# A change to a kernel

A Trainium2 kernel in raw Bass. Each change is traced through the code before it is run; then its result is given, and at the end why.

## The inputs

From the reference program:

~~~python
kernel_name = 'mk_conv_preact_d4_conv_nhwc768_r4_c496a2'
~~~

The reference program's inputs, by name, type and shape:

~~~text
x: float32 [16, 14, 14, 192]
L0_conv_Wx: float32 [576, 192]
L0_conv_bx: float32 [576]
L0_conv_Wh: float32 [576, 192]
L0_conv_bh: float32 [576]
L0_conv_Wp: float32 [192, 192]
L1_conv_qkv_w: float32 [192, 576]
L1_conv_qkv_b: float32 [576]
L1_conv_proj_w: float32 [192, 192]
L1_conv_proj_b: float32 [192]
L1_conv_rel_pos_h: float32 [31, 16]
L1_conv_rel_pos_w: float32 [31, 16]
L2_conv_gate_w: float32 [8, 192]
L2_conv_fc1_w: float32 [8, 512, 192]
L2_conv_fc1_b: float32 [8, 512]
L2_conv_fc2_w: float32 [8, 192, 512]
L2_conv_fc2_b: float32 [8, 192]
L2_conv_w1_w: float32 [512, 192]
L2_conv_w1_b: float32 [512]
L2_conv_w3_w: float32 [512, 192]
L2_conv_w3_b: float32 [512]
L2_conv_w2_w: float32 [192, 512]
L2_conv_w2_b: float32 [192]
L3_conv_qkv_w: float32 [576, 192]
L3_conv_qkv_b: float32 [576]
L3_conv_proj_w: float32 [192, 192]
L3_conv_proj_b: float32 [192]
L3_conv_rel_pos_h: float32 [27, 16]
L3_conv_rel_pos_w: float32 [27, 16]
~~~

## The kernel

This version passes the check below. Parts that the changes do not touch are left out, as marked.

~~~python
import numpy as np
import concourse.bass as bass
from concourse import mybir
from contextlib import ExitStack
f32, f32r = mybir.dt.float32, mybir.dt.float32r
bf16, fp16 = mybir.dt.bfloat16, mybir.dt.float16
ALU = mybir.AluOpType
ACT = mybir.ActivationFunctionType
AXIS = mybir.AxisListType
B, H, W, C = 16, 14, 14, 192
T = H * W
N = B * T
CP, CB = 96, 2
HEADS, HD = 12, 16
PAIRS = HEADS // 2
G, GC = 32, C // 32
E, F = 8, 512
FB = F // 128
TB = 2 * T
NT = N // TB
TH = T // 2
HSCALE = 2048.0
EPS = 1e-5
NEG = -3.0e38
class Scope:
    def __init__(self, nc, tag):
        self.nc, self.tag, self.stack, self.sems = nc, tag, ExitStack(), []
    def __enter__(self):
        self.stack.__enter__()
        return self
    def __exit__(self, *e):
        if self.sems:
            self.nc.clear_and_free_semaphores(self.sems)
            self.nc.all_engine_barrier()
        return self.stack.__exit__(*e)
    def sb(self, name, shape, dt=f32):
        return self.stack.enter_context(self.nc.sbuf_tensor(f"{self.tag}_{name}", shape, dt))
    def ps(self, name, banks=1):
        return self.stack.enter_context(self.nc.psum_tensor(f"{self.tag}_{name}", [128, banks, 512], f32))
# ... lines 40 to 143 stand in the diff
    eng.tensor_tensor(low, whole, high.bitcast(f32), ALU.subtract).then_inc(low_ready, 1)
def product3(pe, out, wh, wl, xh, xl, start=True, stop=True, blocks=CB):
    terms = [(w, x, k) for k in range(blocks) for w, x in ((wh, xh), (wl, xh), (wh, xl))]
# ... lines 147 to 153 stand in the diff
        wl = s.sb("wl", [CP, CB, 6, 128], f32r)
        bx, bh, bias, bias_s = s.sb("bx", [128, 6]), s.sb("bh", [128, 6]), s.sb("bias", [128, 6]), s.sb("bias_s", [128, 6])
        whole = s.sb("whole", [128, 2, TB])
# ... lines 157 to 162 stand in the diff
        p0, r1, p1, r2, p2 = s.sem("p0"), s.sem("r1"), s.sem("p1"), s.sem("r2"), s.sem("p2")
        def view(x):
            return x.rearrange("p (b t) -> p t b", b=2)
# ... lines 166 to 178 stand in the diff
                            pe.wait_ge(moved, i - 3)
                        product3(pe, ps[:, i % 4, :TB], lambda k: wh[:, k, j, :], lambda k: wl[:, k, j, :],
                                 lambda k: xh[:, k, n * TB:(n + 1) * TB],
# ... lines 182 to 187 stand in the diff
                        i, g = n * 6 + j, n * 4 + j
                        act.wait_ge(summed, i + 1)
                        if j < 4:
                            if g >= 2:
                                act.wait_ge(p2, g - 1)
                            act.activation(whole[:, g % 2, :], ps[:, i % 4, :TB], ACT.Identity, scale=HSCALE,
                                           bias=bias_s[:, j:j + 1]).then_inc(moved, 1)
                        else:
                            act.activation(cand_in[:, :, j - 4, 2 * n:2 * n + 2], view(ps[:, i % 4, :TB]), ACT.Identity,
                                           bias=bias[:, j:j + 1]).then_inc(moved, 1)
# ... lines 198 to 209 stand in the diff
                        dst = [gates_in[:, :, p, j, 2 * n:2 * n + 2] for p in range(3)]
# ... lines 211 to 213 left out
                        dve.tensor_tensor(view(rest[:, g % 2, :]), view(whole[:, g % 2, :]), dst[0], ALU.subtract).then_inc(r1, 1)
# ... lines 215 to 217 left out
                        dve.tensor_tensor(dst[2], view(rest[:, g % 2, :]), dst[1], ALU.subtract).then_inc(p2, 1)
                dve.wait_ge(p2, NT * 4)
def gru(nc, gates_in, cand_in, state, wh_dram, bhn_dram, ident_dram):
    STEPS = 14
    with Scope(nc, "gru") as s:
# ... lines 223 to 227 left out
        largest, scale, unscale = s.sb("largest", [128, 1]), s.sb("scale", [128, 1]), s.sb("unscale", [128, 1])
# ... lines 229 to 237 left out
        loaded, prep, weights_ready = s.sem("loaded"), s.sem("prep"), s.sem("weights_ready")
        most_ready, most_turned, all_ready, spread, scale_ready = (
# ... lines 240 to 250 left out
            def _(sp):
                sp.dma_start(w[:, :, :, :, :], wh_dram).then_inc(loaded, 16)
                sp.dma_start(ident32[:, :], ident_dram).then_inc(loaded, 16)
                sp.dma_start(bhn[:, :], bhn_dram).then_inc(loaded, 16)
# ... lines 255 to 368 left out
            def _(act):
                with act.Fori(0, T // STEPS) as it:
                    for u in range(STEPS):
                        t, b = it * STEPS + u, u % 2
                        act.wait_ge(r_summed, t + 1)
                        act.activation(tr[:, b, :], ps_r[:, b, :2 * B], ACT.Tanh, scale=unscale[:, 0:1]).then_inc(tr_ready, 1)
                        act.wait_ge(z_summed, t + 1)
                        act.activation(tz[:, b, :], ps_z[:, b, :2 * B], ACT.Tanh, scale=unscale[:, 0:1]).then_inc(tz_ready, 1)
                        act.wait_ge(cand_ready, t + 1)
                        act.activation(tn[:, b, :], cand[:, b, :], ACT.Tanh).then_inc(tn_ready, 1)
def gru_out(nc, state, wp_dram, x_sb, x_dram):
    with Scope(nc, "go") as s:
        w = s.sb("w", [128, 2, CB, CP])
        ps = s.ps("ps", 4)
        loaded, summed, added, stored = s.sem("loaded"), s.sem("summed"), s.sem("added"), s.sem("stored")
        with nc.Block() as block:
            @block.sync
            def _(sp):
                sp.dma_start(w[:, 0, :, :], wp_dram[0:128]).then_inc(loaded, 16)
                sp.dma_start(w[0:64, 1, :, :], wp_dram[128:192]).then_inc(loaded, 16)
                for n in range(NT):
                    sp.wait_ge(added, 2 * n + 2)
                    sp.dma_start(x_dram[:, :, n * TB:(n + 1) * TB], x_sb[:, :, n * TB:(n + 1) * TB]).then_inc(stored, 16)
                sp.wait_ge(stored, 16 * NT)
            @block.tensor
            def _(pe):
                pe.wait_ge(loaded, 32)
                for n in range(NT):
                    for m in range(CB):
                        i = 2 * n + m
                        if i >= 4:
                            pe.wait_ge(added, i - 3)
                        for k, rows in ((0, 128), (1, 64)):
                            last = pe.matmul(ps[:CP, i % 4, :TB], w[:rows, k, m, :],
                                             state[:rows, 1:T + 1, k, 2 * n:2 * n + 2].rearrange("p t b -> p b t"),
                                             start=k == 0, stop=k == 1)
                        last.then_inc(summed, 1)
            @block.vector
            def _(dve):
                for n in range(NT):
                    for m in range(CB):
                        i = 2 * n + m
                        dve.wait_ge(summed, i + 1)
                        x = x_sb[:, m, n * TB:(n + 1) * TB]
                        dve.scalar_tensor_tensor(x, ps[:CP, i % 4, :TB], 1.0 / HSCALE, x, ALU.mult, ALU.add).then_inc(added, 1)
# ... lines 414 to 432 stand in the diff
    with Scope(nc, tag) as s:
        qk = s.sb("qk", [128, N], f32r)
        q = [s.sb("q_a", [128, N], f32r), s.sb("q_b", [128, N], f32r)]
        k = [s.sb("k_a", [128, N], f32r), s.sb("k_b", [128, N], f32r)]
        rel = s.sb("rel", [128, N], f32r)
# ... lines 438 to 445 stand in the diff
        hx = s.sb("hx", [128, 2, TB], f32r)
        mx = s.sb("mx", [128, 2, 4])
        mt = s.sb("mt", [128, 2, 64])
        p32, ph, pl = s.sb("p32", [128, 2, 2, TB]), s.sb("ph", [128, 3, 2, TB], f32r), s.sb("pl", [128, 2, 2, TB], f32r)
        o = s.sb("o", [33, 2, 2, TB])
        sel = s.sb("sel", [128, T])
        ps = s.ps("ps", 8)
        S_BANK, ITEM_BANK, T_BANK, O_BANK = 0, 2, 3, 7
# ... lines 454 to 459 stand in the diff
        vh_ready, vl_ready = s.sem("vh_ready"), s.sem("vl_ready")
        wv_in, wvh_ready, wvl_ready, v_summed, v_ready = (s.sem(n) for n in ("wv_in", "wvh_ready", "wvl_ready", "v_summed", "v_ready"))
        item_summed, item_high, item_low = s.sem("item_summed"), s.sem("item_high"), s.sem("item_low")
        qk_moved, rel_moved = ([s.sem(f"{n}_{half}_moved") for half in ("first", "second")] for n in ("qk", "rel"))
# ... lines 464 to 475 left out
        def items_of_step(i):
            first = sum(ITEMS_OF_STEP[:i])
            return list(range(first, first + ITEMS_OF_STEP[i]))
        with nc.Block() as block:
            @block.sync
            def _(sp):
# ... lines 482 to 487 left out
                def move(half, parts, moved):
                    cols = slice(half * N // 2, (half + 1) * N // 2)
# ... lines 490 to 497 stand in the diff
                sp.dma_start(sel[:, :], sel_dram).then_inc(loaded, 16)
                sp.dma_start(ident[:TH, :], ident_dram).then_inc(loaded, 16)
# ... lines 500 to 507 left out
                def body(p, last):
                    for j in range(NT):
                        sp.wait_ge(o_ready, p * B + 2 * j + 2)
                        cols = slice(j * TB, (j + 1) * TB)
# ... lines 512 to 532 left out
            @block.gpsimd
# ... lines 534 to 539 stand in the diff
                for b in range(B):
                    for head in range(2):
                        pool.tensor_copy(k[head][:, b * T:(b + 1) * T], sel[:, :]).then_inc(const_ready, 1)
                def body(p, last):
                    for b in range(B):
# ... lines 545 to 548 left out
                        pool.tensor_tensor(pl[:TH, b % 2, :, :], p32[:TH, b % 2, :, :], ph[:TH, b % 3, :, :].bitcast(f32),
                                           ALU.subtract).then_inc(pl_ready, 1)
                for_all_pairs(pool, body)
            @block.tensor
            def _(pe):
                def item(p, n):
# ... lines 555 to 561 left out
                    if n < NT:
                        cols = slice(n * TB, (n + 1) * TB)
# ... lines 564 to 618 left out
                def body(p, last):
                    for i in range(B + 4):
# ... lines 621 to 629 left out
                        if 1 <= i <= B:
# ... lines 631 to 640 stand in the diff
                            pe.wait_ge(v_ready, i - 1)
                        tok = slice(i * TH, (i + 1) * TH)
                        product3(pe, ps[:TH, V_BANK + i % 2, :C], lambda c: xh[:CP, c, tok], lambda c: xl[:CP, c, tok],
                                 lambda c: wvh[:, c, :], lambda c: wvl[:, c, :]).then_inc(v_summed, 1)
                pe.wait_ge(v_ready, 2 * B)
# ... lines 646 to 648 left out
            def _(act):
                def item(p, n):
                    act.wait_ge(item_summed, ITEMS * p + n + 1)
                    if n < NT:
                        if isinstance(p, int) and p == 0 and n >= 2:
                            act.wait_ge(item_low, n - 1)
                        act.activation(hx[:, n % 2, :], ps[:, item_bank(p, n), :TB], ACT.Copy, scale=signs[:, 0:1]).then_inc(item_high, 1)
# ... lines 656 to 660 left out
                def body(p, last):
                    for i in range(1, B + 4):
                        items = [] if last else items_of_step(i)
                        if i <= B:
                            b = i - 1
                            cols = slice(b * T, (b + 1) * T)
                            act.wait_ge(x_ready, p * B + b + 1)
                            for head in range(2):
                                r = 64 + 32 * head
                                act.activation(q[head][64:66, cols], ps[r:r + 2, O_BANK, :T], ACT.Copy).then_inc(x_copied, 1)
                        for n in items[:1]:
                            item(p + 1, n)
                        if 2 <= i <= B + 1:
# ... lines 674 to 680 left out
                            act.activation(ph[:TH, c % 3, :, :], banks, ACT.Exp).then_inc(p_ready, 1)
# ... lines 682 to 687 stand in the diff
                    item(0, n)
                for_all_pairs(act, body)
            @block.vector
            def _(dve):
                def split_w(p):
# ... lines 693 to 695 left out
                    dve.tensor_tensor(wl[:, :, :], wp, wh[:, :, :].bitcast(f32), ALU.subtract).then_inc(wl_ready, 1)
# ... lines 697 to 706 left out
                def body(p, last):
                    for i in range(B + 4):
                        items = [] if last else items_of_step(i)
                        if i < B:
# ... lines 711 to 715 left out
                            high, low = mt[:TH, :, 0:33:32], mt[:TH, :, 1:34:32]
# ... lines 717 to 724 left out
                        if i == 1:
# ... lines 726 to 729 left out
                            dve.tensor_tensor(vlo, vp, vhi.bitcast(f32), ALU.subtract).then_inc(vl_ready, 1)
                        for n in items[:1]:
                            item(p + 1, n)
                        if i >= 4:
# ... lines 734 to 737 left out
                                dve.wait_ge(o_free[j % 2], 8 * B * p + 32 * (j // 2) + 16)
# ... lines 739 to 756 stand in the diff
def rel_in(ps, bank):
    return ps[:28, bank, :448].rearrange("p (u b w) -> p u b w", u=2, b=B)
def rel_out(rel, j, low):
    part = 0 if j < 7 else 32
    n = 2 * (j % 7)
    tile = rel[low + part:low + part + 28, :].rearrange("p (b h w) -> p h b w", b=B, h=H)
    return tile[:, n:n + 2, :, :] if j < 7 else tile.rearrange("p h b w -> p w b h")[:, n:n + 2, :, :]
def project(nc, tag, products, sums, w_dram, b_dram, x_dram, y_dram):
    KC = HEADS * 32 // 128
    SLOTS = 4
    with Scope(nc, tag) as s:
        w = s.sb("w", [128, KC, CB, CP])
        bias = s.sb("bias", [CP, CB])
# ... lines 770 to 774 left out
        ps = s.ps("ps", 4)
        loaded, den_in, rec_ready, rec_stored = (s.sem(n) for n in ("loaded", "den_in", "rec_ready", "rec_stored"))
# ... lines 777 to 780 left out
        with nc.Block() as block:
            @block.sync
            def _(sp):
# ... lines 784 to 786 left out
                for n in range(NT):
                    cols = slice(n * TB, (n + 1) * TB)
# ... lines 789 to 800 left out
            def _(act):
                act.wait_ge(rec_ready, 1)
                act.dma_start(sums.rearrange("h n -> (h n)").rearrange("(p f) -> p f", p=128), rec[:, :]).then_inc(rec_stored, 16)
                for n in range(NT):
                    act.wait_ge(added, 2 * n + 2)
                    act.dma_start(y_dram[:, :, n * TB:(n + 1) * TB], y[:, n % 2, :, :]).then_inc(stored[n % 2], 16)
            @block.tensor
            def _(pe):
                pe.wait_ge(loaded, 32)
                for n in range(NT):
                    pe.wait_ge(scaled, n + 1)
                    for m in range(CB):
                        i = 2 * n + m
                        if i >= 4:
                            pe.wait_ge(added, i - 3)
                        for k in range(KC):
                            last = pe.matmul(ps[:CP, i % 4, :TB], w[:, k, m, :], hn[:, n % 2, k, :], start=k == 0, stop=k == KC - 1)
                        last.then_inc(summed, 1)
            @block.gpsimd
            def _(pool):
                for n in range(NT):
                    pool.wait_ge(slot_in[n % SLOTS], 16 * LOADS * (n // SLOTS + 1))
                    if n >= 2:
                        pool.wait_ge(summed, 2 * n - 2)
                    pool.tensor_tensor(hn[:, n % 2, :, :], hin[:, n % SLOTS, :, :], rin[:, n % SLOTS, :, :], ALU.mult).then_inc(scaled, 1)
            @block.vector
            def _(dve):
                dve.wait_ge(den_in, 16)
                dve.reciprocal(rec[:, :], den[:, :]).then_inc(rec_ready, 1)
                dve.wait_ge(loaded, 32)
                for n in range(NT):
                    dve.wait_ge(slot_in[n % SLOTS], 16 * LOADS * (n // SLOTS + 1))
                    if n >= 2:
                        dve.wait_ge(stored[n % 2], 16 * (n // 2))
                    for m in range(CB):
                        i = 2 * n + m
                        dve.wait_ge(summed, i + 1)
                        dve.scalar_tensor_tensor(y[:, n % 2, m, :], ps[:CP, i % 4, :TB], bias[:, m:m + 1], xin[:, n % SLOTS, m, :],
                                                 ALU.add, ALU.add).then_inc(added, 1)
def attention_layer(nc, tag, ins, x_in, y_out, scratch):
# ... lines 841 to 855 stand in the diff
        gh, gl = s.sb("gh", [CP, CB, E], f32r), s.sb("gl", [CP, CB, E], f32r)
        ident = s.sb("ident", [128, TH])
        first = s.sb("first", [128, E])
        by_expert = s.sb("by_expert", [E, N])
        logit, seen = s.sb("logit", [128, HALVES, E]), s.sb("seen", [128, HALVES, E])
        key, pick1, pick2 = s.sb("key", [128, HALVES, E]), s.sb("pick1", [128, HALVES, E]), s.sb("pick2", [128, HALVES, E])
# ... lines 862 to 880 stand in the diff
                             lambda k: xh[:, k, t * TB:(t + 1) * TB], lambda k: xl[:, k, t * TB:(t + 1) * TB]).then_inc(summed, 1)
# ... lines 882 to 886 left out
                for i in range(HALVES):
                    last = pe.transpose(ps[:2 * E, i // 4, (i % 4) * TH:(i % 4 + 1) * TH], wt[:TH, i, :], ident[:TH, :])
                    if i % 4 == 3:
# ... lines 890 to 895 stand in the diff
                act.wait_ge(m_diff, 1)
                act.activation(e2[:TH, :], d[:TH, :], ACT.Exp).then_inc(e2_ready, 1)
                for t in range(NT):
                    act.wait_ge(back_turned, t + 1)
                    act.activation(w_rows[:, t * TB:(t + 1) * TB], ps[:2 * E, t, :TB], ACT.Copy).then_inc(rows_ready, 1)
# ... lines 901 to 908 stand in the diff
                    ins.then_inc(chain, 1)
# ... lines 910 to 912 left out
                rank = first[:TH, :].rearrange("p (a e) -> p a e", a=1).to_broadcast([TH, HALVES, E])
                def largest(values, m, pick):
                    link(dve.tensor_reduce(m[:TH, :], values[:TH, :, :], AXIS.X, ALU.max))
                    link(dve.tensor_tensor(key[:TH, :, :], values[:TH, :, :], over(m), ALU.is_equal))
                    link(dve.tensor_tensor(key[:TH, :, :], key[:TH, :, :], rank, ALU.mult))
# ... lines 918 to 935 left out
def experts(nc, xh, xl, w_rows, w1_dram, b1_dram, w2_dram, b2_dram, pick_dram, x_sb):
    with Scope(nc, "ex") as s:
# ... lines 938 to 949 left out
        high_ready, low_ready, pick_ready = s.sem("high_ready"), s.sem("low_ready"), s.sem("pick_ready")
# ... lines 951 to 961 left out
            def _(sp):
                for e in range(E):
                    if e >= 1:
                        sp.wait_ge(low_ready, 2 * e)
                    sp.dma_start(w1[:, :, :], w1_dram[e]).then_inc(big_in, 16)
                    sp.dma_start(w2[:, :, :], w2_dram[e]).then_inc(big_in, 16)
                    if e >= 2:
                        sp.wait_ge(y_ready, 2 * NT * (e - 1))
                    for dst, src in ((b1, b1_dram), (b2, b2_dram), (pick32, pick_dram)):
                        sp.dma_start(dst[:, e % 2, :], src[e]).then_inc(small_in[e % 2], 16)
# ... lines 972 to 1055 left out
            def _(pool):
                def body(e, u, first, last):
                    for t in range(NT):
                        for m in range(CB):
                            pool.wait_ge(y_ready, (e * NT + t) * 2 + m + 1)
                            x = x_sb[:, m, t * TB:(t + 1) * TB]
                            pool.tensor_tensor(x, x, y[:, t % 2, m, :], ALU.add).then_inc(x_added, 1)
                for_all_experts(pool, body)
                pool.wait_ge(x_added, 2 * NT * E)
def shared_expert(nc, xh, xl, w13_dram, b13_dram, w2_dram, b2_dram, x_sb, y_dram):
    with Scope(nc, "sh") as s:
# ... lines 1067 to 1076 left out
        loaded, high_ready, low_ready = s.sem("loaded"), s.sem("high_ready"), s.sem("low_ready")
# ... lines 1078 to 1080 left out
        with nc.Block() as block:
            @block.sync
            def _(sp):
                for dst, src in ((w13[:, :, :, :], w13_dram), (w2[:, :, :], w2_dram), (b13[:, :, :], b13_dram), (b2[:, :], b2_dram)):
                    sp.dma_start(dst, src).then_inc(loaded, 16)
                for t in range(NT):
                    sp.wait_ge(y_ready, 2 * t + 2)
                    sp.dma_start(y_dram[:, :, t * TB:(t + 1) * TB], y[:, t % 2, :, :]).then_inc(stored[t % 2], 16)
                for slot in range(2):
                    sp.wait_ge(stored[slot], 8 * NT)
            @block.tensor
            def _(pe):
                def down(t):
                    pe.wait_ge(hh_ready, 4 * t + 4)
                    pe.wait_ge(hl_ready, 4 * t + 4)
                    for m in range(CB):
                        if t >= 1:
                            pe.wait_ge(y_ready, 2 * t + m - 1)
                        cols = slice(m * CP, (m + 1) * CP)
# ... lines 1100 to 1132 left out
            def _(dve):
# ... lines 1134 to 1146 left out
                for i in range(4 * NT + 1):
                    if i < 4 * NT:
# ... lines 1149 to 1153 left out
                        dve.scalar_tensor_tensor(h32[:, i % 2, :], ps_3[:, i % 2, :TB], b13[:, 1, i % 4:i % 4 + 1], g[:, i % 2, :],
                                                 ALU.add, ALU.mult).then_inc(h32_ready, 1)
                    if i >= 1:
# ... lines 1157 to 1159 left out
                        dve.tensor_tensor(hl[:, t % 2, f, :], h32[:, j % 2, :], hh[:, t % 2, f, :].bitcast(f32),
                                          ALU.subtract).then_inc(hl_ready, 1)
# ... lines 1162 to 1164 left out
def experts_layer(nc, ins, x_in, y_out):
    with Scope(nc, "l2") as s:
# ... lines 1167 to 1175 stand in the diff
    scratch = {n: nc.dram_tensor(n, sh, f32, kind="Internal").ap() for n, sh in
               (("x1", [CP, CB, N]), ("x2", [CP, CB, N]), ("x3", [CP, CB, N]), ("products", [HEADS, 32, N]), ("sums", [HEADS, N]))}
    if only in (None, 0):
        gru_layer(nc, ins, ins["x"], scratch["x1"] if stop_after > 0 else out)
    if stop_after >= 1 and only in (None, 1):
        attention_layer(nc, "l1", ins, ins["x"] if only else scratch["x1"], scratch["x2"] if stop_after > 1 else out, scratch)
    if stop_after >= 2 and only in (None, 2):
        experts_layer(nc, ins, ins["x"] if only else scratch["x2"], scratch["x3"] if stop_after > 2 else out)
    if stop_after >= 3 and only in (None, 3):
        attention_layer(nc, "l3", ins, ins["x"] if only else scratch["x3"], out, scratch)
def selectors():
# ... lines 1187 to 1192 left out
    signs = np.repeat(np.array([[-1, 0], [1, 1], [-HD ** -0.5, 0], [HD ** -0.5, HD ** -0.5]], np.float32), 16, 0)
    return sel, np.tile(signs, (2, 1))
def lay_out_attention(tag, wqkv, bqkv, wo, bo, rel_h, rel_w):
    o = {}
    rows = wqkv.reshape(C, 3, PAIRS, 2, HD)
    cols = [rows[:, part, :, head] for head in range(2) for part in (0, 0, 1, 1)]
# ... lines 1199 to 1260 left out
    ins = {k[3:-5]: nc.dram_tensor(k, v.shape, mybir.dt.from_np(v.dtype), kind="ExternalInput").ap() for k, v in arrays.items()}
# ... lines 1262 to 1265 left out
~~~

## The check

Each version is built for the chip and then run in the instruction-level simulator with its race detector on. The run must end, and the outputs must be finite and agree with the reference within bounds. A version can fail by a data race, a semaphore race, a deadlock, NaN or inf, wrong values, a read of memory that it has not written, or a refusal by the build. The simulator fills memory that was never written with NaN and refuses most reads of bytes that still belong to an earlier tile. The race detector takes semaphore waits and drains, with what follows from them, as order. Queue order serves between TensorE's matmuls and transposes, except in the row-tile case below; on another engine it does not order a compute instruction's write after an earlier compute instruction's read, whatever the distance. It also counts as data races, when nothing orders them, two engines on one PSUM bank and 32-partition quadrant, reads included; two matmuls from different row tiles of one tiling mode into one bank and quadrant; and two Pool instructions in which different Q7 cores both read or both write the same 16 partitions, the cores being counted from each operand's start partition. A wait on an engine's compute instruction covers its earlier compute instructions. Most reads of SBUF or PSUM bytes last written under another tensor's name are refused, padding included.

## Change 1, to the kernel above

~~~diff
--- before.py
+++ after.py
@@ -40,104 +40,97 @@
     def sem(self, name):
         self.sems.append(self.nc.alloc_semaphore(f"{self.tag}_{name}"))
         return self.sems[-1]
-def load_x(nc, tag, x_dram, x_sb):
-    with Scope(nc, tag) as s:
-        loaded = s.sem("loaded")
-        with nc.Block() as block:
-            @block.sync
-            def _(sp):
-                sp.dma_start(x_sb[:, :, :], x_dram).then_inc(loaded, 16)
-                sp.wait_ge(loaded, 16)
-def norm(nc, tag, x_sb, group_avg, xh, xl, one_row=False):
-    with Scope(nc, tag) as s:
-        stats = s.sb("stats", [CP, CB, B, 6])
-        mv = s.sb("mv", [CP, CB, B, 2])
-        dev = s.sb("dev", [CP, CB, B])
-        spread = s.sb("spread", [CP, CB, B])
-        mean_g = s.sb("mean_g", [CP, CB, B])
-        std = s.sb("std", [CP, CB, B])
-        rstd = s.sb("rstd", [CP, CB, B])
-        shift = s.sb("shift", [CP, CB, B])
-        avg = s.sb("avg", [CP, CP])
-        eps = s.sb("eps", [CP, 1])
-        xn = s.sb("xn", [CP, 4, T])
-        ps_mean, ps_var = s.ps("ps_mean"), s.ps("ps_var")
-        avg_in, chan, chan2 = s.sem("avg_in"), s.sem("chan"), s.sem("chan2")
-        mean_ready, var_ready, mean_copied = s.sem("mean_ready"), s.sem("var_ready"), s.sem("mean_copied")
-        dev_ready, dev2, spread_ready = s.sem("dev_ready"), s.sem("dev2"), s.sem("spread_ready")
-        std_ready, rstd_ready, shift_ready = s.sem("std_ready"), s.sem("rstd_ready"), s.sem("shift_ready")
-        xn_ready, xh_ready, xl_ready = s.sem("xn_ready"), s.sem("xh_ready"), s.sem("xl_ready")
-        eps_ready, row_ready = s.sem("eps_ready"), s.sem("row_ready")
-        with nc.Block() as block:
-            @block.sync
-            def _(sp):
-                sp.dma_start(avg[:, :], group_avg).then_inc(avg_in, 16)
-            @block.gpsimd
-            def _(pool):
-                if one_row:
-                    pool.memset(xh[CP:CP + 1, :, :].bitcast(f32), 1.0).then_inc(row_ready, 1)
-                    pool.memset(xl[CP:CP + 1, :, :].bitcast(f32), 0.0).then_inc(row_ready, 1)
-                    pool.wait_ge(row_ready, 2)
-            @block.vector
-            def _(dve):
-                dve.memset(eps[:, :], EPS).then_inc(eps_ready, 1)
-                for k in range(CB):
-                    for b in range(B):
-                        dve.bn_stats(stats[:, k, b, :], x_sb[:, k, b * T:(b + 1) * T]).then_inc(chan, 1)
-                dve.wait_ge(chan, CB * B)
-                for k in range(CB):
-                    for b in range(B):
-                        dve.bn_aggr(mv[:, k, b, :], stats[:, k, b, :]).then_inc(chan2, 1)
-                dve.wait_ge(mean_ready, 1)
-                dve.tensor_copy(mean_g[:, :, :].rearrange("p k b -> p (k b)"), ps_mean[:CP, 0, :CB * B]).then_inc(mean_copied, 1)
-                dve.wait_ge(mean_copied, 1)
-                dve.tensor_tensor(dev[:, :, :], mv[:, :, :, 0], mean_g[:, :, :], ALU.subtract).then_inc(dev_ready, 1)
-                dve.wait_ge(dev_ready, 1)
-                dve.tensor_tensor(spread[:, :, :], dev[:, :, :], dev[:, :, :], ALU.mult).then_inc(dev2, 1)
-                dve.wait_ge(dev2, 1)
-                dve.tensor_tensor(spread[:, :, :], spread[:, :, :], mv[:, :, :, 1], ALU.add).then_inc(spread_ready, 1)
-                dve.wait_ge(std_ready, 1)
-                dve.reciprocal(rstd[:, :, :], std[:, :, :]).then_inc(rstd_ready, 1)
-                dve.wait_ge(rstd_ready, 1)
-                dve.scalar_tensor_tensor(shift[:, :, :].rearrange("p k b -> p (k b)"), mean_g[:, :, :].rearrange("p k b -> p (k b)"), -1.0,
-                                         rstd[:, :, :].rearrange("p k b -> p (k b)"), ALU.mult, ALU.mult).then_inc(shift_ready, 1)
-                dve.wait_ge(shift_ready, 1)
-                tiles = [(k, b) for b in range(B) for k in range(CB)]
-                def low(n):
-                    k, b = tiles[n]
-                    dve.wait_ge(xh_ready, n + 1)
-                    dve.wait_ge(xn_ready, n + 1)
-                    dve.tensor_tensor(xl[:CP, k, b * T:(b + 1) * T], xn[:, n % 4, :],
-                                      xh[:CP, k, b * T:(b + 1) * T].bitcast(f32), ALU.subtract).then_inc(xl_ready, 1)
-                for n, (k, b) in enumerate(tiles):
-                    if n >= 4:
-                        dve.wait_ge(xl_ready, n - 3)
-                    dve.tensor_scalar(xn[:, n % 4, :], x_sb[:, k, b * T:(b + 1) * T], rstd[:, k, b:b + 1],
-                                      shift[:, k, b:b + 1], ALU.mult, ALU.add).then_inc(xn_ready, 1)
-                    if n >= 2:
-                        low(n - 2)
-                low(len(tiles) - 2)
-                low(len(tiles) - 1)
-                dve.wait_ge(xl_ready, len(tiles))
-            @block.tensor
-            def _(pe):
-                pe.wait_ge(avg_in, 16)
-                pe.wait_ge(chan2, CB * B)
-                pe.matmul(ps_mean[:CP, 0, :CB * B], avg[:, :], mv[:, :, :, 0], start=True, stop=True).then_inc(mean_ready, 1)
-                pe.wait_ge(spread_ready, 1)
-                pe.matmul(ps_var[:CP, 0, :CB * B], avg[:, :], spread[:, :, :], start=True, stop=True).then_inc(var_ready, 1)
-            @block.scalar
-            def _(act):
-                act.wait_ge(eps_ready, 1)
-                act.wait_ge(var_ready, 1)
-                act.activation(std[:, :, :].rearrange("p k b -> p (k b)"), ps_var[:CP, 0, :CB * B], ACT.Sqrt,
-                               bias=eps[:, :]).then_inc(std_ready, 1)
-                act.wait_ge(shift_ready, 1)
-                for b in range(B):
-                    for k in range(CB):
-                        act.activation(xh[:CP, k, b * T:(b + 1) * T], x_sb[:, k, b * T:(b + 1) * T], ACT.Identity,
-                                       scale=rstd[:, k, b:b + 1], bias=shift[:, k, b:b + 1]).then_inc(xh_ready, 1)
-                act.wait_ge(xh_ready, B * CB)
+class GroupNorm:
+    CHUNK = 4
+    def __init__(self, s, x, xh, xl, one_row=False, xn=None):
+        self.x, self.xh, self.xl, self.one_row = x, xh, xl, one_row
+        self.stats, self.mv = s.sb("stats", [CP, CB, B, 6]), s.sb("mv", [CP, CB, B, 2])
+        self.dev, self.spread, self.mean_g, self.std, self.rstd, self.shift = (
+            s.sb(n, [CP, CB, B]) for n in ("dev", "spread", "mean_g", "std", "rstd", "shift"))
+        self.avg, self.eps = s.sb("avg", [CP, CP]), s.sb("eps", [CP, 1])
+        self.xn = s.sb("xn", [CP, CB, 2, T]) if xn is None else xn
+        self.x_in, self.avg_in, self.chan, self.chan2, self.mean_ready, self.var_ready = (
+            s.sem(n) for n in ("x_in", "avg_in", "chan", "chan2", "mean_ready", "var_ready"))
+        self.mean_copied, self.dev_ready, self.dev2, self.spread_ready, self.std_ready, self.rstd_ready = (
+            s.sem(n) for n in ("mean_copied", "dev_ready", "dev2", "spread_ready", "std_ready", "rstd_ready"))
+        self.shift_ready, self.xn_ready, self.xh_ready, self.eps_ready, self.row_ready = (
+            s.sem(n) for n in ("shift_ready", "xn_ready", "xh_ready", "eps_ready", "row_ready"))
+        self.low_ready = [s.sem("low0_ready"), s.sem("low1_ready")]
+        self.x_chunk = [s.sem(f"x_chunk{n}") for n in range(B // self.CHUNK)]
+    def await_images(self, eng, count):
+        for k in range(CB):
+            eng.wait_ge(self.low_ready[k], count)
+    def load(self, sp, x_dram, group_avg):
+        sp.dma_start(self.avg[:, :], group_avg).then_inc(self.avg_in, 16)
+        for n, loaded in enumerate(self.x_chunk):
+            cols = slice(n * self.CHUNK * T, (n + 1) * self.CHUNK * T)
+            for k in range(CB):
+                sp.dma_start(self.x(k, cols), x_dram[:, k, cols]).then_inc(loaded, 16)
+    def statistics(self, dve, mean_sums):
+        dve.memset(self.eps[:, :], EPS).then_inc(self.eps_ready, 1)
+        for b in range(B):
+            if b % self.CHUNK == 0:
+                dve.wait_ge(self.x_chunk[b // self.CHUNK], 16 * CB)
+            for k in range(CB):
+                dve.bn_stats(self.stats[:, k, b, :], self.x(k, slice(b * T, (b + 1) * T))).then_inc(self.chan, 1)
+        dve.wait_ge(self.chan, CB * B)
+        for k in range(CB):
+            for b in range(B):
+                dve.bn_aggr(self.mv[:, k, b, :], self.stats[:, k, b, :]).then_inc(self.chan2, 1)
+        dve.wait_ge(self.mean_ready, 1)
+        dve.tensor_copy(self.mean_g[:, :, :].rearrange("p k b -> p (k b)"), mean_sums).then_inc(self.mean_copied, 1)
+        dve.wait_ge(self.mean_copied, 1)
+        dve.tensor_tensor(self.dev[:, :, :], self.mv[:, :, :, 0], self.mean_g[:, :, :], ALU.subtract).then_inc(self.dev_ready, 1)
+        dve.wait_ge(self.dev_ready, 1)
+        dve.tensor_tensor(self.spread[:, :, :], self.dev[:, :, :], self.dev[:, :, :], ALU.mult).then_inc(self.dev2, 1)
+        dve.wait_ge(self.dev2, 1)
+        dve.tensor_tensor(self.spread[:, :, :], self.spread[:, :, :], self.mv[:, :, :, 1], ALU.add).then_inc(self.spread_ready, 1)
+    def normalize(self, dve):
+        dve.wait_ge(self.std_ready, 1)
+        dve.reciprocal(self.rstd[:, :, :], self.std[:, :, :]).then_inc(self.rstd_ready, 1)
+        dve.wait_ge(self.rstd_ready, 1)
+        dve.scalar_tensor_tensor(self.shift[:, :, :].rearrange("p k b -> p (k b)"), self.mean_g[:, :, :].rearrange("p k b -> p (k b)"), -1.0,
+                                 self.rstd[:, :, :].rearrange("p k b -> p (k b)"), ALU.mult, ALU.mult).then_inc(self.shift_ready, 1)
+        dve.wait_ge(self.shift_ready, 1)
+        for b in range(B + 1):
+            if b < B:
+                if b >= 2:
+                    self.await_images(dve, b - 1)
+                for k in (1, 0):
+                    dve.tensor_scalar(self.xn[:, k, b % 2, :], self.x(k, slice(b * T, (b + 1) * T)), self.rstd[:, k, b:b + 1],
+                                      self.shift[:, k, b:b + 1], ALU.mult, ALU.add).then_inc(self.xn_ready, 1)
+            if b >= 1:
+                self.low(dve, b - 1, 0)
+    def low(self, eng, b, k):
+        cols = slice(b * T, (b + 1) * T)
+        eng.wait_ge(self.xh_ready, CB * b + CB)
+        eng.wait_ge(self.xn_ready, CB * b + CB)
+        eng.tensor_tensor(self.xl[:CP, k, cols], self.xn[:, k, b % 2, :], self.xh[:CP, k, cols].bitcast(f32),
+                          ALU.subtract).then_inc(self.low_ready[k], 1)
+    def gpsimd(self, pool):
+        if self.one_row:
+            pool.memset(self.xh[CP:CP + 1, :, :].bitcast(f32), 1.0).then_inc(self.row_ready, 1)
+            pool.wait_ge(self.row_ready, 1)
+            pool.memset(self.xl[CP:CP + 1, :, :].bitcast(f32), 0.0).then_inc(self.row_ready, 1)
+            pool.wait_ge(self.row_ready, 2)
+        for b in range(B):
+            self.low(pool, b, 1)
+    def tensor(self, pe, mean_sums, var_sums):
+        pe.wait_ge(self.avg_in, 16)
+        pe.wait_ge(self.chan2, CB * B)
+        pe.matmul(mean_sums, self.avg[:, :], self.mv[:, :, :, 0], start=True, stop=True).then_inc(self.mean_ready, 1)
+        pe.wait_ge(self.spread_ready, 1)
+        pe.matmul(var_sums, self.avg[:, :], self.spread[:, :, :], start=True, stop=True).then_inc(self.var_ready, 1)
+    def scalar(self, act, var_sums):
+        act.wait_ge(self.eps_ready, 1)
+        act.wait_ge(self.var_ready, 1)
+        act.activation(self.std[:, :, :].rearrange("p k b -> p (k b)"), var_sums, ACT.Sqrt, bias=self.eps[:, :]).then_inc(self.std_ready, 1)
+        act.wait_ge(self.shift_ready, 1)
+        for b in range(B):
+            for k in range(CB):
+                cols = slice(b * T, (b + 1) * T)
+                act.activation(self.xh[:CP, k, cols], self.x(k, cols), ACT.Identity, scale=self.rstd[:, k, b:b + 1],
+                               bias=self.shift[:, k, b:b + 1]).then_inc(self.xh_ready, 1)
 def split(eng, whole, high, low, high_ready, low_ready, count):
     eng.tensor_copy(high, whole).then_inc(high_ready, 1)
     eng.wait_ge(high_ready, count + 1)
@@ -147,7 +140,7 @@
     for n, (w, x, k) in enumerate(terms):
         last = pe.matmul(out, w(k), x(k), start=start and n == 0, stop=stop and n == len(terms) - 1)
     return last
-def gru_inputs(nc, xh, xl, wx_dram, bx_dram, bh_dram, gates_in, cand_in):
+def gru_inputs(nc, x_in, group_avg, x_sb, xh, xl, wx_dram, bx_dram, bh_dram, gates_in, cand_in):
     with Scope(nc, "gi") as s:
         w = s.sb("w", [CP, CB, 6, 128])
         wh = s.sb("wh", [CP, CB, 6, 128], f32r)
@@ -157,6 +150,8 @@
         rest = s.sb("rest", [128, 2, TB])
         rest2 = s.sb("rest2", [128, 2, TB])
         ps = s.ps("ps", 4)
+        mean_sums, var_sums = (s.ps(n)[:CP, 0, :CB * B] for n in ("mean_sums", "var_sums"))
+        norm = GroupNorm(s, lambda k, cols: x_sb[:, k, cols], xh, xl)
         loaded, wh_ready, wl_ready = s.sem("loaded"), s.sem("wh_ready"), s.sem("wl_ready")
         bias_ready, biass_ready = s.sem("bias_ready"), s.sem("biass_ready")
         summed, moved, cand_ready = s.sem("summed"), s.sem("moved"), s.sem("cand_ready")
@@ -166,13 +161,19 @@
         with nc.Block() as block:
             @block.sync
             def _(sp):
+                norm.load(sp, x_in, group_avg)
                 sp.dma_start(w[:, :, :, :], wx_dram).then_inc(loaded, 16)
                 sp.dma_start(bx[:, :], bx_dram).then_inc(loaded, 16)
                 sp.dma_start(bh[:, :], bh_dram).then_inc(loaded, 16)
+            @block.gpsimd
+            def _(pool):
+                norm.gpsimd(pool)
             @block.tensor
             def _(pe):
+                norm.tensor(pe, mean_sums, var_sums)
                 pe.wait_ge(wl_ready, 1)
                 for n in range(NT):
+                    norm.await_images(pe, 2 * n + 2)
                     for j in range(6):
                         i = n * 6 + j
                         if i >= 4:
@@ -182,6 +183,7 @@
                                  lambda k: xl[:, k, n * TB:(n + 1) * TB]).then_inc(summed, 1)
             @block.scalar
             def _(act):
+                norm.scalar(act, var_sums)
                 act.wait_ge(biass_ready, 1)
                 for n in range(NT):
                     for j in range(6):
@@ -198,12 +200,14 @@
                 act.wait_ge(moved, 6 * NT)
             @block.vector
             def _(dve):
+                norm.statistics(dve, mean_sums)
                 dve.wait_ge(loaded, 48)
                 split(dve, w[:, :, :, :], wh[:, :, :, :], wl[:, :, :, :], wh_ready, wl_ready, 0)
                 dve.tensor_tensor(bias[:, 0:4], bx[:, 0:4], bh[:, 0:4], ALU.add).then_inc(bias_ready, 1)
                 dve.tensor_copy(bias[:, 4:6], bx[:, 4:6]).then_inc(bias_ready, 1)
                 dve.wait_ge(bias_ready, 2)
                 dve.tensor_scalar(bias_s[:, :], bias[:, :], HSCALE, None, ALU.mult).then_inc(biass_ready, 1)
+                norm.normalize(dve)
                 for n in range(NT):
                     for j in range(4):
                         g = n * 4 + j
@@ -414,19 +418,17 @@
 def gru_layer(nc, ins, x_in, y_out):
     with Scope(nc, "l0") as s:
         x_sb = s.sb("x", [CP, CB, N])
-        load_x(nc, "l0x", x_in, x_sb)
         with Scope(nc, "l0g") as s3:
             gates_in = s3.sb("gates_in", [128, T, 3, 4, B], bf16)
             cand_in = s3.sb("cand_in", [128, T, 2, B])
             with Scope(nc, "l0n") as s2:
                 xh, xl = s2.sb("xh", [CP, CB, N], f32r), s2.sb("xl", [CP, CB, N], f32r)
-                norm(nc, "n0", x_sb, ins["group_avg"], xh, xl)
-                gru_inputs(nc, xh, xl, ins["wx"], ins["bx"], ins["bh"], gates_in, cand_in)
+                gru_inputs(nc, x_in, ins["group_avg"], x_sb, xh, xl, ins["wx"], ins["bx"], ins["bh"], gates_in, cand_in)
             with Scope(nc, "l0s") as s2:
                 state = s2.sb("state", [128, T + 1, 2, B])
                 gru(nc, gates_in, cand_in, state, ins["wh"], ins["bhn"], ins["ident128"])
                 gru_out(nc, state, ins["wp"], x_sb, y_out)
-def attention(nc, tag, xh, xl, v, wv_dram, bv_dram, w_dram, signs_dram, rel_dram, sel_dram, ident_dram, products, sums):
+def attention(nc, tag, x_in, group_avg, xh, xl, v, wv_dram, bv_dram, w_dram, signs_dram, rel_dram, sel_dram, ident_dram, products, sums):
     ITEMS = NT + H
     ITEMS_OF_STEP = [2 if i in (5, 9, 13, 16, 17) else 1 if 1 <= i <= 17 else 0 for i in range(B + 4)]
     QK_MOVES, REL_MOVES = 12 * 16, 8 * 16
@@ -438,8 +440,7 @@
         vs = s.sb("vs", [128, 2 * B, 2, 33], f32r)
         w = s.sb("w", [CP + 1, PAIRS, CB, 128])
         wh, wl = s.sb("wh", [CP + 1, CB, 128], f32r), s.sb("wl", [CP + 1, CB, 128], f32r)
-        wv, wvh, wvl = s.sb("wv", [CP, CB, C]), s.sb("wvh", [CP, CB, C], f32r), s.sb("wvl", [CP, CB, C], f32r)
-        bias_v = s.sb("bias_v", [128, C])
+        wvh, wvl = s.sb("wvh", [CP, CB, C], f32r), s.sb("wvl", [CP, CB, C], f32r)
         signs = s.sb("signs", [128, 2])
         rh, rl = s.sb("rh", [128, H + W, 28], f32r), s.sb("rl", [128, H + W, 28], f32r)
         ident = s.sb("ident", [128, TH])
@@ -454,6 +455,10 @@
         FIRST_BANKS, V_BANK = 4, 6
         def item_bank(p, n):
             return ITEM_BANK + n % FIRST_BANKS if isinstance(p, int) and p == 0 else ITEM_BANK
+        norm = GroupNorm(s, lambda block, cols: q[block][:CP, cols].bitcast(f32), xh, xl, one_row=True,
+                         xn=p32[:CP, :, :, T:])
+        wv, bias_v = p32[:CP, 0, :, :C], p32[:TH, 1, 0, :C]
+        mean_sums, var_sums = ps[:CP, 0, :CB * B], ps[:CP, 1, :CB * B]
         rw = rel[:, :(H + W) * 28].bitcast(f32).rearrange("p (n c) -> p n c", c=28)
         loaded, const_ready, zeroed, q_zero = (s.sem(n) for n in ("loaded", "const_ready", "zeroed", "q_zero"))
         rh_ready, rl_ready, wh_ready, wl_ready = (s.sem(n) for n in ("rh_ready", "rl_ready", "wh_ready", "wl_ready"))
@@ -490,8 +495,9 @@
                     for dst, at, src, first, rows in parts:
                         sp.dma_start(dst[at:at + rows, cols].bitcast(f32),
                                      src[first:first + rows, cols].bitcast(f32)).then_inc(moved[half], 16)
-                sp.dma_start(wv[:, :, :], wv_dram).then_inc(wv_in, 16)
-                sp.dma_start(bias_v[:TH, :], bv_dram).then_inc(wv_in, 16)
+                norm.load(sp, x_in, group_avg)
+                sp.dma_start(wv, wv_dram).then_inc(wv_in, 16)
+                sp.dma_start(bias_v, bv_dram).then_inc(wv_in, 16)
                 sp.dma_start(w[:, :, :, :], w_dram).then_inc(loaded, 16)
                 sp.dma_start(rw, rel_dram).then_inc(loaded, 16)
                 sp.dma_start(signs[:, :], signs_dram).then_inc(loaded, 16)
@@ -534,6 +540,9 @@
             def _(pool):
                 pool.memset(mt[:, :, :], 0.0).then_inc(zeroed, 1)
                 pool.memset(vs[:, :, :, 32:33].bitcast(f32), 1.0).then_inc(zeroed, 1)
+                pool.wait_ge(zeroed, 2)
+                norm.gpsimd(pool)
+                norm.await_images(pool, B)
                 for head in range(2):
                     pool.memset(q[head][:, :].bitcast(f32), 0.0).then_inc(q_zero, 1)
                 pool.wait_ge(loaded, 80)
@@ -631,10 +640,14 @@
                             logits_by_key(p, i - 1)
                         for n in items[1:]:
                             item(p + 1, n)
+                norm.tensor(pe, mean_sums, var_sums)
                 pe.wait_ge(zeroed, 2)
                 pe.wait_ge(rl_ready, 1)
                 pe.wait_ge(wvl_ready, 1)
+                pe.wait_ge(norm.row_ready, 2)
                 for n in range(ITEMS):
+                    if n < NT:
+                        norm.await_images(pe, 2 * n + 2)
                     item(0, n)
                     for i in values_of_item(n):
                         if i >= 2:
@@ -682,6 +695,7 @@
                             act.activation(p32[:TH, c % 2, :, :], banks, ACT.Exp).then_inc(p_ready, 1)
                         for n in items[1:]:
                             item(p + 1, n)
+                norm.scalar(act, var_sums)
                 act.wait_ge(loaded, 80)
                 act.wait_ge(rl_ready, 1)
                 for n in range(ITEMS):
@@ -739,18 +753,20 @@
                             dve.tensor_copy(o[:, j % 2, :, c % 2 * T:c % 2 * T + T], two(ps[:33, O_BANK, :TB])).then_inc(o_ready, 1)
                         for n in items[1:]:
                             item(p + 1, n)
+                norm.statistics(dve, mean_sums)
                 for slot in range(2):
                     dve.memset(o[:, slot, :, :], 0.0).then_inc(o_free[slot], 16)
                 dve.wait_ge(wv_in, 32)
-                split(dve, wv[:, :, :], wvh[:, :, :], wvl[:, :, :], wvh_ready, wvl_ready, 0)
+                split(dve, wv, wvh[:, :, :], wvl[:, :, :], wvh_ready, wvl_ready, 0)
                 dve.wait_ge(loaded, 80)
                 split_w(0)
                 split(dve, rw, rh[:, :, :], rl[:, :, :], rh_ready, rl_ready, 0)
+                norm.normalize(dve)
                 for n in range(ITEMS):
                     item(0, n)
                     for i in values_of_item(n):
                         dve.wait_ge(v_summed, i + 1)
-                        dve.tensor_tensor(v[:TH, i, :], ps[:TH, V_BANK + i % 2, :C], bias_v[:TH, :], ALU.add).then_inc(v_ready, 1)
+                        dve.tensor_tensor(v[:TH, i, :], ps[:TH, V_BANK + i % 2, :C], bias_v, ALU.add).then_inc(v_ready, 1)
                 dve.wait_ge(v_ready, 2 * B)
                 dve.wait_ge(zeroed, 2)
                 for_all_pairs(dve, body)
@@ -841,15 +857,11 @@
     with Scope(nc, tag) as s:
         xh, xl = s.sb("xh", [CP + 1, CB, N], f32r), s.sb("xl", [CP + 1, CB, N], f32r)
         v = s.sb("v", [128, 2 * B, C])
-        with Scope(nc, tag + "x") as s2:
-            x_sb = s2.sb("x", [CP, CB, N])
-            load_x(nc, tag + "ld", x_in, x_sb)
-            norm(nc, tag + "n", x_sb, ins["group_avg"], xh, xl, one_row=True)
-        attention(nc, tag + "a", xh, xl, v, ins[tag + "_wv"], ins[tag + "_bv"], ins[tag + "_wqk"], ins["signs"], ins[tag + "_rel"],
+        attention(nc, tag + "a", x_in, ins["group_avg"], xh, xl, v, ins[tag + "_wv"], ins[tag + "_bv"], ins[tag + "_wqk"], ins["signs"], ins[tag + "_rel"],
                   ins["sel"], ins["ident98"],
                   scratch["products"], scratch["sums"])
     project(nc, tag + "p", scratch["products"], scratch["sums"], ins[tag + "_wo"], ins[tag + "_bo"], x_in, y_out)
-def route(nc, xh, xl, gate_dram, first_dram, ident_dram, w_rows):
+def route(nc, x_in, group_avg, x_sb, xh, xl, gate_dram, first_dram, ident_dram, w_rows):
     HALVES = 2 * B
     with Scope(nc, "ro") as s:
         g = s.sb("g", [CP, CB, E])
@@ -862,19 +874,27 @@
         m1, m2, km, d, e2, den, w1, w2 = (s.sb(n, [128, HALVES]) for n in "m1 m2 km d e2 den w1 w2".split())
         wt = s.sb("wt", [128, HALVES, 2 * E])
         ps = s.ps("ps", 8)
+        norm = GroupNorm(s, lambda k, cols: x_sb[:, k, cols], xh, xl)
+        mean_sums, var_sums = ps[:CP, 5, :CB * B], ps[:CP, 6, :CB * B]
         loaded, gh_ready, gl_ready, summed = (s.sem(n) for n in ("loaded", "gh_ready", "gl_ready", "summed"))
         copied, turned, chain, m_diff, e2_ready = (s.sem(n) for n in ("copied", "turned", "chain", "m_diff", "e2_ready"))
         wt_ready, back_turned, rows_ready = (s.sem(n) for n in ("wt_ready", "back_turned", "rows_ready"))
         with nc.Block() as block:
             @block.sync
             def _(sp):
+                norm.load(sp, x_in, group_avg)
                 sp.dma_start(g[:, :, :], gate_dram).then_inc(loaded, 16)
                 sp.dma_start(ident[:TH, :], ident_dram).then_inc(loaded, 16)
                 sp.dma_start(first[:TH, :], first_dram).then_inc(loaded, 16)
+            @block.gpsimd
+            def _(pool):
+                norm.gpsimd(pool)
             @block.tensor
             def _(pe):
+                norm.tensor(pe, mean_sums, var_sums)
                 pe.wait_ge(gl_ready, 1)
                 for t in range(NT):
+                    norm.await_images(pe, 2 * t + 2)
                     if t >= 4:
                         pe.wait_ge(copied, t - 3)
                     product3(pe, ps[:E, t % 4, :TB], lambda k: gh[:, k, :], lambda k: gl[:, k, :],
@@ -890,6 +910,7 @@
                         last.then_inc(back_turned, 1)
             @block.scalar
             def _(act):
+                norm.scalar(act, var_sums)
                 for t in range(NT):
                     act.wait_ge(summed, t + 1)
                     act.activation(by_expert[:, t * TB:(t + 1) * TB], ps[:E, t % 4, :TB], ACT.Copy).then_inc(copied, 1)
@@ -901,8 +922,10 @@
                 act.wait_ge(rows_ready, NT)
             @block.vector
             def _(dve):
+                norm.statistics(dve, mean_sums)
                 dve.wait_ge(loaded, 48)
                 split(dve, g[:, :, :], gh[:, :, :], gl[:, :, :], gh_ready, gl_ready, 0)
+                norm.normalize(dve)
                 done = [0]
                 def link(ins):
                     done[0] += 1
@@ -1167,9 +1190,7 @@
         x_sb = s.sb("x", [CP, CB, N])
         xh, xl = s.sb("xh", [CP, CB, N], f32r), s.sb("xl", [CP, CB, N], f32r)
         w_rows = s.sb("w_rows", [2 * E, N], f32r)
-        load_x(nc, "l2ld", x_in, x_sb)
-        norm(nc, "l2n", x_sb, ins["group_avg"], xh, xl)
-        route(nc, xh, xl, ins["gate"], ins["first"], ins["ident98"], w_rows)
+        route(nc, x_in, ins["group_avg"], x_sb, xh, xl, ins["gate"], ins["first"], ins["ident98"], w_rows)
         experts(nc, xh, xl, w_rows, ins["fc1"], ins["fc1_b"], ins["fc2"], ins["fc2_b"], ins["pick"], x_sb)
         shared_expert(nc, xh, xl, ins["w13"], ins["b13"], ins["w2"], ins["w2_b"], x_sb, y_out)
 def build(nc, ins, out, stop_after=99, only=None):
~~~

### Trace

1. Inventory, in diff order.
- `load_x` and `norm` become the class `GroupNorm`. It adds sems `x_in`, `low_ready[2]` and `x_chunk[4]`. `xn` is [96,2,2,196], and the low parts for k=1 move to Pool.
- `gru_inputs` gains two PSUM banks and the norm parts on SP, Pool, PE, ACT and DVE.
- `gru_layer` drops `load_x` and `norm`.
- `attention` drops its own `wv` and `bias_v`. Both and `xn` now lie in `p32`, x lies in `q[0]` and `q[1]`, and the sums use banks 0 and 1. Pool's zeroing of `q` moves behind the norm.
- `route` uses banks 5 and 6 for the sums. `experts_layer` drops `load_x` and `norm`.

2. Loading. Each chunk sem gets two DMAs of 16, and DVE waits `16 * CB` = 32, the full count of both. No other DMA shares the sem, so a partial count cannot pass (the Trainium skill's page on DMA says only the full increment means landed). `avg_in` has one DMA and a wait of 16. `x_in` is allocated and never used, which is harmless. Chunks cover images 0-3 up to 12-15, and `bn_stats` waits at b=0, 4, 8 and 12. ACT and `tensor_scalar` read x only after `shift_ready`, which follows all four waits.

3. Statistics chain. DVE: `chan` 32, then `bn_aggr`; PE: `chan2` 32, mean matmul; DVE: `mean_ready`, copy, `mean_copied`, `dev`, `dev2`, `spread_ready`; PE: var matmul; ACT: `eps_ready`, `var_ready`, Sqrt; DVE: `rstd`, `shift`. Each same-engine read-after-write has a wait, one of the cures that the Trainium skill's VectorE page names. `mv` is read back by DVE after `mean_ready`, and PE had waited `chan2`. The cycle check: PE does nothing before `norm.tensor`, and ACT nothing before `norm.scalar`. Between `statistics` and `normalize`, DVE waits only on DMAs and its own split. No loop.

4. Does the two-slot `xn` ring get overwritten early? At b=0 there is no wait and slots [k,0] are written. At b=1, slots [k,1] are written and then `low(0,0)` runs. At b=2, `await_images(1)` needs `low_ready[0]`>=1, issued in trip 1, and `low_ready[1]`>=1 from Pool; both are readers of slot 0. At b=9 it waits for 8, so images 0..7 are done and slot 1 is free. At b=15 it waits for 14, so image 13 is done. Trip 16 runs only `low(15,0)`. Pool needs `xh_ready` and `xn_ready` 2b+2, produced by ACT and by both k writes of trip b, before any wait on Pool for that image. The order `(1, 0)` does not matter, since the wait asks for both. Each low sem has one incrementing engine.

5. Consumers of `xh` and `xl`. `await_images(2n+2)`: n=0 covers images 0 and 1, tokens 0..391; n=7 waits 16. The low instruction waited on `xh_ready`, so PE's wait orders ACT's write as well. In attention, `values_of_item` is left out. After item n, halves 0..4n+3 are safe; spreading 32 halves over 22 items, or four per item over the first eight, stays within that. Nothing printed contradicts it.

6. Row 96 of the images: Pool memsets `xh` and `xl` with `row_ready` waits 1 and 2, and PE waits `norm.row_ready` 2 before item 0. Pool's low writes partitions 0..95 of `xl`, so its Q7 cores never write the 16-partition group of these row memsets. The preceding `mt` and `vs` memsets are waited at `zeroed` 2.

7. x inside `q`. DMA writes `q[block][:CP, cols].bitcast(f32)`, the same form as the existing moves. Can Pool's memset of `q` overtake a reader? It follows `await_images(pool, 16)`. `low(15,k)` waited `xh_ready` 32 (ACT's last read) and `xn_ready` 32 (DVE's last read); `bn_stats` is behind `chan`. DMA writes were waited before those. Later writers are SP's moves and ACT's copies at rows 64:66. The `q_zero` wait is in left-out lines, and the diff does not touch it; the sem and its two increments are unchanged. ACT's `x_ready` comes in the pair body.

8. `p32` aliases. Columns 196..391 of the first 96 partitions hold `xn`. `wv` is slot 0, columns 0..191, shape [96,2,192]. `bias_v` is slot 1, head 0, columns 0..191 on 98 partitions. All disjoint, as 192 < 196. Written and read under the single name `p32`, so no stale-name refusal. First overwrite is ACT's Exp in the body. `bias_v` reads end with `v_ready` 32, on which PE waits before the pair bodies' logits; `wv` reads precede `wvl_ready`, and `xn` reads precede the last images. The Exp writes all of `[:TH, c % 2, :, :]`, so no leftovers reach Pool.

9. PSUM. Attention: sums in banks 0 and 1; pair 0 items use 2..5, values use 6 and 7. DVE's mean read precedes `spread_ready`; ACT's var read precedes `std_ready`, hence every image PE awaits. Logits reuse banks 0 and 1 afterwards. Route: gate products use banks 0..3, sums 5 and 6, and any reuse by transposes comes after `await_images`, so neither read overlaps a PE write. `gru_inputs`: 4+1+1 = 6 banks of 8.

10. Space. `gru_inputs`: x 25088, gates 75264, cand 25088, xh and xl 50176, three weights 18432, four biases 96, whole/rest/rest2 9408, sum 203552. Norm adds 768+256+768+384+4+3136 = 5316, total 208868. The usable space is about 208 KiB, leaving about 4,000, and padding of a few small tensors is under 200. Attention loses 1536+768 = 2304 and gains 768+256+768+384+4 = 2180, so it shrinks (HEADS is 12, so six pairs). Route is far below.

11. Operands. Pool writing an f32r output in `tensor_tensor` also occurs in `pl`; all Pool operands are SBUF. `mean_sums` is read by DVE and `var_sums` by ACT, legal for PSUM. Shapes: `mean_sums` [96,32] against moving [96,2,16]. At scope end, each norm increment has been waited on, so clearing races with nothing visible.

12. Forecast: the riskiest access is Pool's `memset` of `q`, which holds x. `norm.await_images(pool, B)` closes it through `xh_ready` 32 and `xn_ready` 32. No failing line was found, and the remaining doubt is in left-out lines such as `values_of_item` and the `q_zero` wait. The version should pass.

Verdict before the run: it passes the check (chance of passing: 85 in 100).

### Result

The version passed the check.

## Why change 1 passed

A near version was refused by the build:

~~~text
AssertionError: ran out of SBUF while allocating tensor l1a_mean_g (dt.float32[96, 2, 16]); need 128B, have 96B (base=229248, top=229344)
  line 457, in attention: norm = GroupNorm(s, lambda block, cols: q[block][:CP, cols].bitcast(f32), xh, xl, one_row=True)
  line 48, in __init__: self.dev, self.spread, self.mean_g, self.std, self.rstd, self.shift = (
  line 49, in <genexpr>: s.sb(n, [CP, CB, B]) for n in ("dev", "spread", "mean_g", "std", "rstd", "shift"))
  line 37, in sb: return self.stack.enter_context(self.nc.sbuf_tensor(f"{self.tag}_{name}", shape, dt))
~~~

From that version to this one (the hunks that bear on the fault; 5 others are left out):

~~~diff
--- before.py
+++ after.py
@@ -43,5 +43,5 @@
 class GroupNorm:
     CHUNK = 4
-    def __init__(self, s, x, xh, xl, one_row=False):
+    def __init__(self, s, x, xh, xl, one_row=False, xn=None):
         self.x, self.xh, self.xl, self.one_row = x, xh, xl, one_row
         self.stats, self.mv = s.sb("stats", [CP, CB, B, 6]), s.sb("mv", [CP, CB, B, 2])
@@ -49,5 +49,5 @@
             s.sb(n, [CP, CB, B]) for n in ("dev", "spread", "mean_g", "std", "rstd", "shift"))
         self.avg, self.eps = s.sb("avg", [CP, CP]), s.sb("eps", [CP, 1])
-        self.xn = s.sb("xn", [CP, CB, 2, T])
+        self.xn = s.sb("xn", [CP, CB, 2, T]) if xn is None else xn
         self.x_in, self.avg_in, self.chan, self.chan2, self.mean_ready, self.var_ready = (
             s.sem(n) for n in ("x_in", "avg_in", "chan", "chan2", "mean_ready", "var_ready"))
@@ -439,6 +441,5 @@
         w = s.sb("w", [CP + 1, PAIRS, CB, 128])
         wh, wl = s.sb("wh", [CP + 1, CB, 128], f32r), s.sb("wl", [CP + 1, CB, 128], f32r)
-        wv, wvh, wvl = s.sb("wv", [CP, CB, C]), s.sb("wvh", [CP, CB, C], f32r), s.sb("wvl", [CP, CB, C], f32r)
-        bias_v = s.sb("bias_v", [128, C])
+        wvh, wvl = s.sb("wvh", [CP, CB, C], f32r), s.sb("wvl", [CP, CB, C], f32r)
         signs = s.sb("signs", [128, 2])
         rh, rl = s.sb("rh", [128, H + W, 28], f32r), s.sb("rl", [128, H + W, 28], f32r)
@@ -455,5 +456,7 @@
         def item_bank(p, n):
             return ITEM_BANK + n % FIRST_BANKS if isinstance(p, int) and p == 0 else ITEM_BANK
-        norm = GroupNorm(s, lambda block, cols: q[block][:CP, cols].bitcast(f32), xh, xl, one_row=True)
+        norm = GroupNorm(s, lambda block, cols: q[block][:CP, cols].bitcast(f32), xh, xl, one_row=True,
+                         xn=p32[:CP, :, :, T:])
+        wv, bias_v = p32[:CP, 0, :, :C], p32[:TH, 1, 0, :C]
         mean_sums, var_sums = ps[:CP, 0, :CB * B], ps[:CP, 1, :CB * B]
         rw = rel[:, :(H + W) * 28].bitcast(f32).rearrange("p (n c) -> p n c", c=28)
~~~

SBUF in `attention` was tight. Every `s.sb` tensor there lives in one scope beside `xh`, `xl` and `v`, and the norm now adds its own to them.

The near version ran out at `l1a_mean_g`: "need 128B, have 96B". `stats` 768, `mv` 256, `dev` 128 and `spread` 128 had been placed, 1280 B, so 1376 B were free before the norm. Still to come were four [96,2,16] tensors (512), `avg` 384, `eps` 4 and an own `xn` of 3136, 4036 B in all.

The passing lines drop `wv` (1536) and `bias_v` (768) as allocations and make them views: `wv, bias_v = p32[:CP, 0, :, :C], p32[:TH, 1, 0, :C]`. `xn=p32[:CP, :, :, T:]` with `if xn is None else xn` avoids the 3136. That makes 1376 + 2304 = 3680 B free against 2180 needed, leaving about 1.5 KB less padding.

The views must not collide: columns 0..191 and 196..391 are disjoint, and `p32` is overwritten only by the pair bodies' Exp, after PE's `pe.wait_ge(v_ready, 2 * B)`. The deciding rule is the builder's allocation limit, from the message.

The trace in hindsight. The forecast was right. Step 10 decided it for space: attention "loses 1536+768 = 2304 and gains 768+256+768+384+4 = 2180", which recounts to 124 B less than before, padding aside. Step 8 decided it for the shared bytes of `p32`. Step 3 is wrong in one detail: between `statistics` and `normalize` in `gru_inputs`, DVE also has `dve.wait_ge(bias_ready, 2)`. Its own instructions raise that semaphore, so there is still no loop.

Step 12 named the `q` memset as riskiest, while the near run broke on space. Step 5 rested on the left-out `values_of_item`, and step 7 left the `q_zero` wait to unseen lines; the pass settles both doubts for the simulator, not for the chip.

To carry over. When a phase with its own scope is merged into a scope that is already nearly full, add up its tensors in bytes against what is left. Where scratch is laid over a later buffer, check that the column ranges are disjoint and that the buffer's first real write waits for the last scratch read.
